# A change to a kernel

A Trainium2 kernel in Tile for eight cores. Each change is traced through the code before it is run; then its result is given, and at the end why.

## The inputs

From the reference program:

~~~python
kernel_name = 'mk_metaformer_d1_conv_nchw96_cbf418'
~~~

The reference program's inputs, by name, type and shape, before any split over the cores:

~~~text
x: bfloat16 [4, 96, 256, 256]
L0_conv_Wv: bfloat16 [96, 96]
L0_conv_bv: bfloat16 [96]
L0_conv_Wqk: bfloat16 [192, 96]
L0_conv_bqk: bfloat16 [192]
L0_conv_Wm1: bfloat16 [2, 256]
L0_conv_bm1: bfloat16 [256]
L0_conv_Wm2: bfloat16 [256, 3]
L0_conv_bm2: bfloat16 [3]
L0_conv_Wdw: bfloat16 [96, 1, 5, 5]
L0_conv_bdw: bfloat16 [96]
L0_conv_Wp: bfloat16 [96, 96]
L0_conv_bp: bfloat16 [96]
L0_ffn_W1: bfloat16 [384, 96]
L0_ffn_b1: bfloat16 [384]
L0_ffn_W2: bfloat16 [96, 384]
L0_ffn_b2: bfloat16 [96]
~~~

## The kernel

This version passes the check below.

~~~python
import numpy as np
import concourse.bass as bass
from concourse import mybir
from concourse.kernels.custom_comms.mesh import tile_mesh_allgather_device
from concourse.replica_groups import get_cc_xor_peer_info
BF = mybir.dt.bfloat16
F16 = mybir.dt.float16
F32 = mybir.dt.float32
I16 = mybir.dt.int16
I32 = mybir.dt.int32
ALU = mybir.AluOpType
ACT = mybir.ActivationFunctionType
AX = mybir.AxisListType
C = 96
HID = 384
NB = 16
T = 2048
SCALE = 32.0 ** -0.5
CHUNKS = [(s,) for s in range(16)]
EARLY = {"x", "sqa", "vc", "q", "k", "vt", "P", "am", "av", "ar", "rf", "rbf", "Rb"}
BOUNDS = (float(np.exp(38.0)), float(np.exp(30.0)), 40.0)
MAGIC = 1.5 * 2.0 ** 31
def input_shard_spec():
    return {"x": (("core_a", "core_b"), None, None, None)}
def _consts():
    ident = np.eye(128, dtype=np.float32)
    d = -(np.arange(15) - 7).astype(np.float32)
    v = np.sign(d) * np.log1p(np.abs(d))
    rel = np.stack([np.repeat(v, 15), np.tile(v, 15)]).astype(np.float32)
    p = np.arange(128)
    my, mx, w2 = (p % 64) // 8, p % 8, p // 64
    n = np.arange(64)
    ny, nx = n // 8, n % 8
    same_c = ((mx[:, None] < 4) == (nx[None] < 4)) | (w2[:, None] == 0)
    same_r = (my[:, None] < 4) == (ny[None] < 4)
    sel = np.zeros((128, 16, 32), np.float32)
    for j in range(16):
        sel[p, j, 2 * j + w2] = 1.0
    flags = np.zeros((2, 128), np.float32)
    flags[1] = 1.0
    return ident, rel, same_c.astype(np.float32), (~same_r).astype(np.float32), sel, flags
def kernel(tc, ins, outs):
    nc = tc.nc
    out = outs[0]
    x = ins["x"]
    hh = nc.sync.partition_id() % 2
    hh = nc.sync.snap(hh)
    ident_c, rel_c, samec_c, diffr_c, sel_c, flags_c = _consts()
    d_ident = nc.inline_tensor(ident_c, name="c_ident")
    d_rel = nc.inline_tensor(rel_c, name="c_rel")
    d_samec = nc.inline_tensor(samec_c, name="c_samec")
    d_diffr = nc.inline_tensor(diffr_c, name="c_diffr")
    d_sel = nc.inline_tensor(sel_c.reshape(128, 512), name="c_sel")
    d_flags = nc.inline_tensor(flags_c, name="c_flags")
    from contextlib import ExitStack
    es = ExitStack()
    with es:
        cp = es.enter_context(tc.tile_pool(name="consts", bufs=1))
        pp = es.enter_context(tc.tile_pool(name="psum", bufs=1, space=bass.MemoryType.PSUM))
        dp = es.enter_context(tc.tile_pool(name="dram", bufs=1, space=bass.MemoryType.DRAM))
        def W(shape, dt, tag, bufs=1):
            return (pools.get("guarded") or (wpb if tag in EARLY else pools["late"])).tile(shape, dt, name=tag, tag=tag, bufs=bufs)
        def PS(tag=None, bufs=None, shape=(128, 512), dt=F32):
            n = int(np.prod(shape[1:]))
            v = pp.tile([128, 512 if dt == F32 else 1024], dt, name="bank", tag="bank", bufs=8)[:shape[0], :n]
            if len(shape) == 3:
                v = v.rearrange("p (a b) -> p a b", b=shape[2])
            return v
        ident = cp.tile([128, 128], BF, name="ident")
        idf16 = cp.tile([128, 128], F16, name="idf16")
        sel = cp.tile([128, 16, 32], BF, name="sel")
        flag = cp.tile([128, 1], F32, name="flag")
        nflag = cp.tile([128, 1], F32, name="nflag")
        ones = cp.tile([128, 1], BF, name="ones")
        pools = {}
        es2 = es.enter_context(ExitStack())
        wpb = es2.enter_context(tc.tile_pool(name="early", bufs=1))
        def load_rows(dst, i0, n):
            xi = x[0]
            if i0 + n <= 126:
                nc.sync.dma_start(dst, xi[:, bass.ds(hh * 128 + (2 + i0), n), :])
            elif i0 >= 126:
                nc.sync.dma_start(dst, xi[:, bass.ds(hh * (-128) + (128 + i0 - 126), n), :])
            else:
                k = 126 - i0
                load_rows(dst[:, 0:k], i0, k)
                load_rows(dst[:, k:n], 126, n - k)
        first_x = {}
        for s_ in range(2):
            first_x[s_] = W([C, T], BF, "x", 3)
            load_rows(first_x[s_][:].rearrange("c (r w) -> c r w", w=256), 2 + 8 * s_, 8)
        stage_pool = tc.tile_pool(name="stage", bufs=1)
        sp = stage_pool.__enter__()
        idst = sp.tile([128, 128], F32, name="idst")
        nc.sync.dma_start(idst[:], d_ident[:, :])
        nc.vector.tensor_copy(ident[:], idst[:])
        nc.vector.tensor_copy(idf16[:], idst[:])
        nc.vector.memset(ones[:], 1.0)
        nc.sync.dma_start(flag[:], d_flags[bass.ds(hh, 1), :].rearrange("a p -> p a"))
        nc.vector.tensor_scalar(nflag[:], flag[:], -1.0, 1.0, op0=ALU.mult, op1=ALU.add)
        gacc = cp.tile([128, NB, 6], F32, name="gacc")
        gmax = cp.tile([C, 64], F32, name="gmax")
        gval = cp.tile([128, 3], F32, name="gval")
        glim = cp.tile([128, 3], F32, name="glim")
        gbit = cp.tile([128, 3], BF, name="gbit")
        gmine = cp.tile([1, 16], F32, name="gmine")
        gall = cp.tile([1, 8, 16], F32, name="gall")
        gsum = cp.tile([1, 1], F32, name="gsum")
        gint = cp.tile([1, 1], I32, name="gint")
        nc.gpsimd.memset(gmax[:], 0.0)
        nc.gpsimd.memset(gval[:], 0.0)
        nc.gpsimd.memset(gmine[:], 0.0)
        for i, b in enumerate(BOUNDS):
            nc.gpsimd.memset(glim[:, i:i + 1], b)
        relt = sp.tile([2, 225], F32, name="relt")
        nc.sync.dma_start(relt[:], d_rel[:, :])
        wm1r = sp.tile([2, 256], BF, name="wm1r")
        nc.sync.dma_start(wm1r[:], ins["L0_conv_Wm1"][:, :])
        wm1 = sp.tile([2, 256], F32, name="wm1")
        nc.vector.tensor_copy(wm1[:], wm1r[:])
        bm1r = sp.tile([128, 2], BF, name="bm1r")
        nc.sync.dma_start(bm1r[:], ins["L0_conv_bm1"][:].rearrange("(i p) -> p i", p=128))
        bm1 = sp.tile([128, 2], F32, name="bm1")
        nc.vector.tensor_copy(bm1[:], bm1r[:])
        wm2r = sp.tile([128, 2, 3], BF, name="wm2r")
        nc.sync.dma_start(wm2r[:], ins["L0_conv_Wm2"][:, :].rearrange("(i p) h -> p i h", p=128))
        wm2 = sp.tile([128, 2, 3], F16, name="wm2")
        nc.vector.tensor_copy(wm2[:], wm2r[:])
        bm2r = sp.tile([128, 3], BF, name="bm2r")
        nc.sync.dma_start(bm2r[:], ins["L0_conv_bm2"][:].partition_broadcast(128))
        hid = sp.tile([128, 2, 15, 15], F32, name="hid")
        for i in range(2):
            ps = PS(shape=(128, 225))
            nc.tensor.matmul(ps[:], wm1[:, i * 128:(i + 1) * 128], relt[:], start=True, stop=True)
            nc.scalar.activation(hid[:, i].rearrange("p a b -> p (a b)"), ps[:], ACT.Relu, bias=bm1[:, i:i + 1])
        mc = sp.tile([128, 64], F32, name="mc")
        mr_ = sp.tile([128, 64], F32, name="mr_")
        nc.sync.dma_start(mc[:], d_samec[:, :])
        nc.sync.dma_start(mr_[:], d_diffr[:, :])
        wT = {}
        for nm, key, bkey, r0 in (("q", "L0_conv_Wqk", "L0_conv_bqk", 0), ("k", "L0_conv_Wqk", "L0_conv_bqk", 96), ("v", "L0_conv_Wv", "L0_conv_bv", 0)):
            raw = sp.tile([C, C], BF, name="raw" + nm)
            nc.sync.dma_start(raw[:], ins[key][r0:r0 + C, :])
            s = sp.tile([C, 1], F32, name="rs" + nm)
            nc.vector.tensor_reduce(s[:], raw[:], AX.X, ALU.add)
            nc.vector.tensor_scalar(s[:], s[:], -1.0 / C, None, op0=ALU.mult)
            cen = sp.tile([C, C], F16, name="cen" + nm)
            nc.vector.tensor_scalar(cen[:], raw[:], s[:, 0:1], None, op0=ALU.add)
            ps = PS(shape=(C, C))
            nc.tensor.matmul(ps[:], cen[:], idf16[:C, :C], start=True, stop=True)
            w = cp.tile([128, C], F16, name="wT" + nm)
            nc.vector.memset(w[C:128, :], 0.0)
            nc.vector.tensor_copy(w[:C, :], ps[:])
            br = sp.tile([C + 1, C], BF, name="br" + nm)
            nc.sync.dma_start(br[C:C + 1, :], ins[bkey][r0:r0 + C].rearrange("(a o) -> a o", a=1))
            nc.vector.tensor_copy(w[C:C + 1, :], br[C:C + 1, :])
            wT[nm] = w
        rawp = sp.tile([C, C], BF, name="rawp")
        nc.sync.dma_start(rawp[:], ins["L0_conv_Wp"][:, :])
        ps = PS(shape=(C, C))
        nc.tensor.matmul(ps[:], rawp[:], ident[:C, :C], start=True, stop=True)
        wpT = cp.tile([128, C], BF, name="wpT")
        nc.vector.memset(wpT[C:128, :], 0.0)
        nc.vector.tensor_copy(wpT[:C, :], ps[:])
        bdw = sp.tile([C, 1], BF, name="bdw")
        nc.sync.dma_start(bdw[:], ins["L0_conv_bdw"][:].rearrange("(o a) -> o a", a=1))
        bpr = sp.tile([C, 1], BF, name="bpr")
        nc.sync.dma_start(bpr[:], ins["L0_conv_bp"][:].rearrange("(o a) -> o a", a=1))
        ps = PS(shape=(C, 1))
        nc.tensor.matmul(ps[:], wpT[:C, :], bdw[:], start=True, stop=True)
        cvec = cp.tile([C, 1], F32, name="cvec")
        nc.vector.tensor_tensor(cvec[:], ps[:], bpr[:], op=ALU.add)
        h8 = sp.tile([128, 2, 2, 8, 15, 8], F16, name="h8")
        for b0 in range(8):
            nc.vector.tensor_copy(h8[:, 0, :, b0], hid[:, :, :, b0:b0 + 8])
            nc.vector.tensor_tensor(h8[:, 1, :, b0], hid[:, :, :, b0:b0 + 8], h8[:, 0, :, b0], op=ALU.subtract)
        w1T = cp.tile([128, HID], F16, name="w1T")
        w2T = cp.tile([128, 3, C], F16, name="w2T")
        b1 = cp.tile([128, 3], F32, name="b1")
        b2 = cp.tile([C, 1], F32, name="b2")
        w1r = [sp.tile([128, C], BF, name="w1r%d" % i) for i in range(3)]
        for i in range(3):
            nc.sync.dma_start(w1r[i][:], ins["L0_ffn_W1"][i * 128:(i + 1) * 128, :])
        w2r = sp.tile([C, HID], BF, name="w2r")
        nc.sync.dma_start(w2r[:], ins["L0_ffn_W2"][:, :])
        b1r = sp.tile([128, 3], BF, name="b1r")
        nc.sync.dma_start(b1r[:], ins["L0_ffn_b1"][:].rearrange("(i p) -> p i", p=128))
        b2r = sp.tile([C, 1], BF, name="b2r")
        nc.sync.dma_start(b2r[:], ins["L0_ffn_b2"][:].rearrange("(p a) -> p a", a=1))
        def ffn_weights():
            def q_mul_tile(dst_f16, src):
                nc.vector.tensor_copy(dst_f16, src)
                nc.vector.tensor_scalar(dst_f16.bitcast(I16), dst_f16.bitcast(I16), MAGIC, MAGIC, op0=ALU.add, op1=ALU.subtract)
            nc.vector.memset(w1T[C:128, :], 0.0)
            for i in range(3):
                rq = sp.tile([128, C], F16, name="w1q%d" % i)
                q_mul_tile(rq[:], w1r[i][:])
                ps = PS(shape=(C, 128), dt=F16)
                nc.tensor.transpose(ps[:], rq[:], idf16[:])
                nc.vector.tensor_copy(w1T[:C, i * 128:(i + 1) * 128], ps[:])
            rq = sp.tile([C, HID], F16, name="w2q")
            q_mul_tile(rq[:], w2r[:])
            for i in range(3):
                ps = PS(shape=(128, C), dt=F16)
                nc.tensor.transpose(ps[:], rq[:, i * 128:(i + 1) * 128], idf16[:C, :C])
                nc.vector.tensor_copy(w2T[:, i, :], ps[:])
            b1h = sp.tile([128, 4], F16, name="b1h")
            nc.vector.tensor_copy(b1h[:, 0:3], b1r[:])
            nc.vector.tensor_copy(b1h[:C, 3:4], b2r[:])
            nc.vector.tensor_scalar(b1h[:, 0:3].bitcast(I16), b1h[:, 0:3].bitcast(I16), MAGIC, MAGIC, op0=ALU.add, op1=ALU.subtract)
            nc.vector.tensor_scalar(b1h[:C, 3:4].bitcast(I16), b1h[:C, 3:4].bitcast(I16), MAGIC, MAGIC, op0=ALU.add, op1=ALU.subtract)
            nc.vector.tensor_copy(b1[:], b1h[:, 0:3])
            nc.vector.tensor_copy(b2[:], b1h[:C, 3:4])
        EB = cp.tile([128, 4, 3, 64], BF, name="EB")
        bias_ps = []
        def bias_sums(n0, n1):
            if n0 == 0:
                bias_ps.append(PS(shape=(64, 64, 3)))
            psb = bias_ps[0]
            for n in range(n0, n1):
                ny, nx = n // 8, n % 8
                for i in range(4):
                    nc.tensor.matmul(psb[:, n, :], h8[:, i // 2, i % 2, 7 - nx, 7 - ny:15 - ny, :].rearrange("p a b -> p (a b)"), wm2[:, i % 2, :], start=(i == 0), stop=(i == 3))
        def bias_table():
            psb = bias_ps[0]
            bsum = sp.tile([128, 64, 3], F32, name="bsum")
            nc.vector.tensor_tensor(bsum[:64], psb[:], bm2r[:64].unsqueeze(1).to_broadcast([64, 64, 3]), op=ALU.add)
            psb = PS(shape=(128, 64, 3))
            nc.tensor.matmul(psb[64:128].rearrange("p n h -> p (n h)"), idst[:64, :64], bsum[:64].rearrange("p n h -> p (n h)"), start=True, stop=True)
            nc.vector.tensor_copy(bsum[64:128], psb[64:128])
            bh = sp.tile([128, 3, 64], F32, name="bh")
            bt3 = sp.tile([128, 3, 64], F32, name="bt3")
            lbs = [sp.tile([128, 3, 64], F32, name="lb%d" % i) for i in range(3)]
            rowf = sp.tile([128, 64], F32, name="rowf")
            nc.vector.tensor_scalar(rowf[:], mr_[:], flag[:, 0:1], None, op0=ALU.mult)
            nc.vector.tensor_scalar(rowf[:], rowf[:], -1.0, 1.0, op0=ALU.mult, op1=ALU.add)
            nc.vector.tensor_copy(bh[:], bsum[:].rearrange("p n h -> p h n"))
            b3 = [128, 3, 64]
            nc.vector.tensor_reduce(gval[:, 2:3], bh[:].rearrange("p h n -> p (h n)"), AX.X, ALU.max)
            nc.sync.dma_start(LBd[:, 0], bh[:])
            both = sp.tile([128, 64], F32, name="both")
            nc.vector.tensor_tensor(both[:], mc[:], rowf[:], op=ALU.mult)
            nc.scalar.activation(EB[:, 0].rearrange("p h n -> p (h n)"), bh[:].rearrange("p h n -> p (h n)"), ACT.Exp)
            for i, m_ in ((1, mc), (2, rowf), (3, both)):
                nc.vector.tensor_scalar(m_[:], m_[:], 100.0, -100.0, op0=ALU.mult, op1=ALU.add)
                bt3 = lbs[i - 1]
                nc.vector.tensor_tensor(bt3[:], bh[:], m_[:].unsqueeze(1).to_broadcast(b3), op=ALU.add)
                nc.sync.dma_start(LBd[:, i], bt3[:])
                nc.scalar.activation(EB[:, i].rearrange("p h n -> p (h n)"), bt3[:].rearrange("p h n -> p (h n)"), ACT.Exp)
        sels = sp.tile([128, 16, 32], F32, name="sels")
        nc.sync.dma_start(sels[:].rearrange("p a b -> p (a b)"), d_sel[:, :])
        nc.vector.tensor_copy(sel[:], sels[:])
        wdr = sp.tile([C, 5, 5], BF, name="wdr")
        nc.sync.dma_start(wdr[:].rearrange("c a b -> c (a b)"), ins["L0_conv_Wdw"][:, 0, :, :].rearrange("c a b -> c (a b)"))
        Z = [dp.tile([C, 3, 20, 2, 32], BF, name="Zd%d" % i) for i in range(2)]
        def put_z(i, w):
            wi = sp.tile([C, 3, 20, 2, 16, 2], BF, name="wi%d" % i)
            for t in range(3):
                for par in range(2):
                    for q in range(2):
                        nc.vector.tensor_copy(wi[:, t, :, par, :, q], w[:, 5 - 2 * t - par + q])
            nc.sync.dma_start(Z[i][:].rearrange("c t r p s -> c (t r p s)"), wi[:].rearrange("c t r p s q -> c (t r p s q)"))
        wz = sp.tile([C, 7, 20, 16], BF, name="wz")
        wf = wz[:].rearrange("c d r s -> c d (r s)")
        nc.vector.memset(wz[:], 0.0)
        for dx in range(5):
            for dy in range(5):
                d = 5 - dx
                o = 16 * dy
                nc.vector.tensor_copy(wf[:, d, o:o + 15 * 17 + 1:17], wdr[:, dy, dx:dx + 1].to_broadcast([C, 16]))
        put_z(0, wz)
        CW = cp.tile([128, 3, 32, 128], BF, name="CWt")
        def load_cw(zt, r0, r1, g0=0, g1=32):
            for c_ in range(3):
                for t in range(3):
                    src = zt[:, t, r0:r1].rearrange("(g c) r p s -> c (r p) g s", c=3)[c_]
                    nc.sync.dma_start(CW[c_ * 40 + 2 * r0:c_ * 40 + 2 * r1, t, g0:g1, c_ * 32:c_ * 32 + 32], src[:, g0:g1])
        def late_taps():
            wl = sp.tile([C, 7, 20, 16], BF, name="wl")
            nc.vector.tensor_copy(wl[:].rearrange("c d r s -> c (d r s)"), wz[:].rearrange("c d r s -> c (d r s)"))
            for (r, s) in ((14, 10), (14, 11), (15, 11), (12, 12), (13, 12), (13, 13)):
                nc.vector.tensor_scalar(wl[:, :, r, s], wl[:, :, r, s], nflag[:C, 0:1], None, op0=ALU.mult)
            wfl = sp.tile([C, 5, 5], F32, name="wfl")
            nc.vector.tensor_scalar(wfl[:], wdr[:], flag[:C, 0:1], None, op0=ALU.mult)
            for (r, s, dy) in ((12, 10, 4), (11, 11, 4), (12, 11, 3), (15, 12, 1), (16, 12, 0), (15, 13, 0)):
                for dx in range(5):
                    d = 5 - dx
                    nc.vector.tensor_tensor(wl[:, d, r, s:s + 1], wl[:, d, r, s:s + 1], wfl[:, dy, dx:dx + 1], op=ALU.add)
            put_z(1, wl)
            stage_pool.__exit__(None, None, None)
            pools["late"] = es2.enter_context(tc.tile_pool(name="late", bufs=1, reuse_waits="tile"))
        LBd = dp.tile([128, 4, 3, 64], F32, name="LBd")
        Vd = dp.tile([C, 132, 2, 130], BF, name="Vd")
        CVd = [dp.tile([C, 16, 2, 128], BF, name="CVd%d" % u) for u in range(8)]
        Rd = [dp.tile([C, 64], BF, name="Rd%d" % s) for s in range(16)]
        every = [nc.dram_tensor("every%d" % c, [8, C, len(bs) * T], BF) for c, bs in enumerate(CHUNKS)]
        mhalf = cp.tile([128, 16], F32, name="mhalf")
        nc.vector.memset(mhalf[:], -0.5)
        xs_t = [cp.tile([128, T], F16, name="xs%d" % i) for i in range(2)]
        ao_t = [cp.tile([128, 8, 256], BF, name="ao%d" % i) for i in range(5)]
        cv_t = [cp.tile([128, 8, 2, 128], BF, name="cv%d" % i) for i in range(2)]
        xe = sp.tile([128, 1024], F16, name="xe")
        tt_t = [cp.tile([128, T], F16, name="tt%d" % i) for i in range(2)]
        ts_t = [cp.tile([128, 128], F16, name="ts%d" % i) for i in range(2)]
        ta_t = [cp.tile([128, 128], F16, name="ta%d" % i) for i in range(2)]
        te = sp.tile([128, 128], F16, name="te")
        pick = cp.tile([128, 16, C], F16, name="pick")
        nc.vector.tensor_copy(pick[:], idf16[:, 0:16].unsqueeze(2).to_broadcast([128, 16, C]))
        for t_ in ts_t + ta_t + [te]:
            nc.gpsimd.memset(t_[:], 0.0)
        xc_t = [cp.tile([C, 512], F16, name="xc%d" % i) for i in range(2)]
        ci_t = cp.tile([128, 32, 130], BF, name="ci")
        for t_ in xs_t + [xe]:
            nc.gpsimd.memset(t_[C:128, :].bitcast(F32), 0.0)
            nc.gpsimd.memset(t_[C:C + 1, :], 1.0)
        def clear_pads(part):
            if part == 0:
                nc.gpsimd.memset(CW[:].rearrange("p a b c -> p (a b c)").bitcast(F32), 0.0)
                nc.gpsimd.memset(ci_t[96:128].rearrange("p a b -> p (a b)").bitcast(F32), 0.0)
            if part == 1:
                for t_ in ao_t:
                    nc.gpsimd.memset(t_[C:128].rearrange("p a b -> p (a b)").bitcast(F32), 0.0)
            if part == 2:
                for t_ in cv_t:
                    nc.gpsimd.memset(t_[C:128].rearrange("p a b c -> p (a b c)").bitcast(F32), 0.0)
                for t_ in tt_t:
                    nc.gpsimd.memset(t_[C:128, :].bitcast(F32), 0.0)
        cen = cp.tile([C, C], F16, name="cen")
        nc.vector.tensor_scalar(cen[:], idf16[:C, :C], 1.0 / C, None, op0=ALU.subtract)
        def evac(e, o, i):
            if e == "v":
                nc.vector.tensor_copy(o, i)
            else:
                nc.scalar.activation(o, i, ACT.Copy)
        class Stats:
            def __init__(self, xt, sq, nch, eps, ts, tag):
                self.__dict__.update(xt=xt, sq=sq, nch=nch, eps=eps, ts=ts, tag=tag)
            def mm(self):
                self.st = st = PS(shape=(128, 2, self.nch))
                for c in range(self.nch):
                    sl = slice(c * 128, (c + 1) * 128)
                    nc.tensor.matmul(st[:, 0, c:c + 1], self.xt[:, sl], ones[:C, :], start=True, stop=True)
                    nc.tensor.matmul(st[:, 1, c:c + 1], self.sq[:, sl], ones[:C, :], start=True, stop=True)
            def small(self):
                nch, tag, st = self.nch, self.tag, self.st
                m = W([128, 16], F32, tag + "m", 2)
                v = W([128, 16], F32, tag + "v", 2)
                self.rr = rr = W([128, 32], F16, tag + "r", 2)
                nc.vector.tensor_scalar(m[:, :nch], st[:, 0, :], 1.0 / C, None, op0=ALU.mult)
                nc.vector.tensor_tensor(v[:, :nch], m[:, :nch], m[:, :nch], op=ALU.mult)
                nc.vector.scalar_tensor_tensor(v[:, :nch], st[:, 1, :], 1.0 / C, v[:, :nch], op0=ALU.mult, op1=ALU.subtract)
                nc.vector.tensor_scalar(v[:, :nch], v[:, :nch], 0.0, self.eps, op0=ALU.max, op1=ALU.add)
                nc.gpsimd.tensor_tensor(rr[:, :nch], v[:, :nch], mhalf[:, :nch], op=ALU.pow)
            def fin(self):
                k = self.nch
                tp = PS(shape=(32, 128), dt=F16)
                nc.tensor.transpose(tp[:k, :], self.rr[:, :k], idf16[:])
                nc.vector.tensor_copy(self.ts[:k, :], tp[:k, :])
            def spread(self, k):
                pr = PS(shape=(C, 512))
                for c in range(4):
                    nc.tensor.matmul(pr[:, c * 128:(c + 1) * 128], pick[:, 4 * k + c, :], self.ts[:], start=True, stop=True)
                return pr
        def vtile():
            vc = W([C, 2216], BF, "vc", 1)
            def view(o):
                return vc[:, o:o + 2080].rearrange("c (r q i) -> c r q i", q=2, i=130)
            return vc, view
        def v_store(vc, view, n, dst_rows):
            nc.gpsimd.tensor_copy(view(0)[:, :n, :, 1:3], view(129)[:, :n, :, 0:2])
            v = view(0)
            nc.gpsimd.tensor_copy(v[:, :n, 0, 0:1], v[:, :n, 0, 2:3])
            nc.gpsimd.tensor_copy(v[:, :n, 1, 0:1], v[:, :n, 1, 1:2])
            nc.gpsimd.tensor_copy(v[:, :n, 0, 129:130], v[:, :n, 0, 128:129])
            nc.gpsimd.tensor_copy(v[:, :n, 1, 129:130], v[:, :n, 1, 127:128])
            for (i0, k0, m) in dst_rows:
                nc.gpsimd.dma_start(Vd[:, i0:i0 + m].rearrange("c r q i -> c (r q i)"), vc[:, k0 * 260:(k0 + m) * 260])
        class Ln1:
            def __init__(self, loads, nrows, ts, xs):
                self.n = nrows * 256
                self.ts, self.xs, self.nrows = ts, xs, nrows
                if "guarded" not in pools and loads[0][1] - 2 in (0, 8):
                    self.xt = first_x[(loads[0][1] - 2) // 8]
                    return
                self.xt = W([C, T], BF, "x", 3)
                xv = self.xt[:, :self.n].rearrange("c (r w) -> c r w", w=256)
                for (k, i0, m) in loads:
                    load_rows(xv[:, k:k + m], i0, m)
            def square(self):
                sq = W([C, T], BF, "sqa", 1)
                nc.gpsimd.tensor_tensor(sq[:, :self.n], self.xt[:, :self.n], self.xt[:, :self.n], op=ALU.mult)
                self.st = Stats(self.xt, sq, self.n // 128, 1e-6, self.ts, "a")
            def apply(self):
                n = self.n
                x3 = self.xt[:, :n].rearrange("c (r w) -> c r w", w=256)
                o3 = self.xs[:C, :n].rearrange("c (w r x) -> c r w x", w=32, x=8)
                def win(a):
                    return a[:, :, 4:252].rearrange("c r (w x) -> c r w x", x=8)
                for k in range(n // 512):
                    r3 = self.st.spread(k)[:].rearrange("c (r w) -> c r w", w=256)
                    xk, ok = x3[:, 2 * k:2 * k + 2], o3[:, 2 * k:2 * k + 2]
                    nc.vector.tensor_tensor(ok[:, :, 0:31, :], win(xk), win(r3), op=ALU.mult)
                    nc.vector.tensor_tensor(ok[:, :, 31, 0:4], xk[:, :, 252:256], r3[:, :, 252:256], op=ALU.mult)
                    nc.vector.tensor_tensor(ok[:, :, 31, 4:8], xk[:, :, 0:4], r3[:, :, 0:4], op=ALU.mult)
                    yield
        class Edge(Ln1):
            def __init__(self):
                Ln1.__init__(self, ((0, 0, 2), (2, 130, 2)), 4, te, xe)
            def v(self):
                vc, view = vtile()
                for k in range(2):
                    ps = PS(shape=(C, 512))
                    nc.tensor.matmul(ps[:].rearrange("c (r w x) -> c r w x", r=2, x=8), wT["v"][:], self.xs[:, 0:1024].rearrange("c (w r x) -> c r w x", w=32, x=8)[:, 2 * k:2 * k + 2], start=True, stop=True)
                    evac("a", view(3)[:, 2 * k:2 * k + 2, :, 0:128].rearrange("c r q i -> c r i q"), ps[:].rearrange("c (r i q) -> c r i q", r=2, q=2))
                v_store(vc, view, 4, ((0, 0, 2), (130, 2, 2)))
        class Band(Ln1):
            def __init__(self, s):
                self.s = s
                self.qkt = [None, None]
                Ln1.__init__(self, ((0, 2 + 8 * s, 8),), 8, ta_t[s % 2], xs_t[s % 2])
            def qk(self, hf):
                qk = self.qkt[hf] = {}
                for nm in ("q", "k"):
                    t_ = W([C, 1024], BF, nm, 2)
                    for e in range(2):
                        ps = PS(shape=(C, 512))
                        nc.tensor.matmul(ps[:], wT[nm][:], self.xs[:, hf * 1024 + e * 512:hf * 1024 + (e + 1) * 512], start=True, stop=True)
                        evac("a", t_[:, e * 512:(e + 1) * 512], ps[:])
                        yield
                    qk[nm] = t_
            def vpoly(self):
                xw = self.xs[:].rearrange("c (w r x) -> c r w x", w=32, x=8)
                vc, view = vtile()
                for k in range(4):
                    ps = PS(shape=(C, 512))
                    nc.tensor.matmul(ps[:].rearrange("c (r w x) -> c r w x", r=2, x=8), wT["v"][:], xw[:, 2 * k:2 * k + 2], start=True, stop=True)
                    evac("a", view(3)[:, 2 * k:2 * k + 2, :, 0:128].rearrange("c r q i -> c r i q"), ps[:].rearrange("c (r i q) -> c r i q", r=2, q=2))
                    yield
                v_store(vc, view, 8, ((2 + 8 * self.s, 0, 8),))
            def vtok(self):
                self.vt = vt = W([128, 16, C], BF, "vt", 2)
                for j0 in range(0, 16, 5):
                    nj = min(5, 16 - j0)
                    ps = PS(shape=(128, 5, C))
                    for j in range(nj):
                        nc.tensor.matmul(ps[:, j, :], self.xs[:, (j0 + j) * 128:(j0 + j + 1) * 128], wT["v"][:], start=True, stop=True)
                    evac("v", vt[:, j0:j0 + nj, :], ps[:, :nj, :])
                    yield
            def scores(self, hf):
                if hf == 0:
                    self.P = W([128, 3, 16, 64], BF, "P", 2)
                P, qk = self.P, self.qkt[hf]
                sps = [PS("s", 3, shape=(128, 8, 64)) for _ in range(3)]
                for j in range(8):
                    if j == 4:
                        yield
                    for w2 in range(2):
                        c0 = (2 * j + w2) * 64
                        for h in range(3):
                            nc.tensor.matmul(sps[h][w2 * 64:(w2 + 1) * 64, j, :], qk["k"][32 * h:32 * h + 32, c0:c0 + 64],
                                             qk["q"][32 * h:32 * h + 32, c0:c0 + 64], start=True, stop=True)
                for h in range(3):
                    nc.scalar.activation(P[:, h, hf * 8:hf * 8 + 8, :], sps[h][:], ACT.Exp, scale=SCALE, accum_out=gacc[:, self.s, hf * 3 + h:hf * 3 + h + 1])
                    e0 = 2 if self.s == NB - 1 else 0
                    nj = 8 if hf == 0 else 7
                    p1 = P[:, h, hf * 8:hf * 8 + nj, :]
                    nc.vector.tensor_tensor(p1, p1, EB[:, e0, h, :].unsqueeze(1).to_broadcast([128, nj, 64]), op=ALU.mult)
                    if hf == 1:
                        p2 = P[:, h, 15, :]
                        nc.vector.tensor_tensor(p2, p2, EB[:, e0 + 1, h, :], op=ALU.mult)
                yield
            def sums(self):
                P, s = self.P, self.s
                Rp = PS("pv", 2, shape=(C, 64))
                for j in range(16):
                    for h in range(3):
                        nc.tensor.matmul(Rp[32 * h:32 * h + 32, :], sel[:, j, :], P[:, h, j, :], start=(j == 0), stop=(j == 15), tile_position=(0, 32 * h))
                rf = W([C, 64], F32, "rf", 2)
                nc.vector.reciprocal(rf[:], Rp[:])
                nc.vector.tensor_tensor(gmax[:], gmax[:], rf[:], op=ALU.max)
                rbf = W([C, 64], BF, "rbf", 2)
                nc.vector.tensor_copy(rbf[:], rf[:])
                nc.sync.dma_start(Rd[s][:, :], rbf[:])
                self.Rb = Rb = W([C, 32, 64], BF, "Rb", 2)
                nc.sync.dma_start(Rb[:].rearrange("p a b -> p (a b)"), Rd[s][:, :].rearrange("(h w) n -> h (w n)", h=3).unsqueeze(1).to_broadcast([3, 32, T]))
            def guarded_scores(self, hf):
                if hf == 0:
                    self.P = W([128, 3, 16, 64], BF, "P", 2)
                    self.Rb = W([C, 32, 64], BF, "Rb", 2)
                    nc.gpsimd.memset(self.Rb[:], 1.0)
                P, qk = self.P, self.qkt[hf]
                e0 = 2 if self.s == NB - 1 else 0
                for h in range(3):
                    ps = PS(shape=(128, 8, 64))
                    for j in range(8):
                        for w2 in range(2):
                            c0 = (2 * j + w2) * 64
                            nc.tensor.matmul(ps[w2 * 64:(w2 + 1) * 64, j, :], qk["q"][32 * h:32 * h + 32, c0:c0 + 64],
                                             qk["k"][32 * h:32 * h + 32, c0:c0 + 64], start=True, stop=True)
                    t_ = W([128, 8, 64], F32, "gt", 2)
                    for (j0, j1, e) in ((0, 8, e0),) if hf == 0 else ((0, 7, e0), (7, 8, e0 + 1)):
                        nc.vector.scalar_tensor_tensor(t_[:, j0:j1], ps[:, j0:j1], SCALE, lbt[:, e, h, :].unsqueeze(1).to_broadcast([128, j1 - j0, 64]), op0=ALU.mult, op1=ALU.add)
                    mx = W([128, 8], F32, "gm", 2)
                    nc.vector.tensor_reduce(mx[:], t_[:], AX.X, ALU.max)
                    nc.vector.tensor_tensor(t_[:], t_[:], mx[:].unsqueeze(2).to_broadcast([128, 8, 64]), op=ALU.subtract)
                    nc.scalar.activation(t_[:], t_[:], ACT.Exp)
                    sm = W([128, 8], F32, "gs", 2)
                    nc.vector.tensor_reduce(sm[:], t_[:], AX.X, ALU.add)
                    nc.vector.reciprocal(sm[:], sm[:])
                    p_ = W([128, 8, 64], BF, "gp", 2)
                    nc.vector.tensor_tensor(p_[:], t_[:], sm[:].unsqueeze(2).to_broadcast([128, 8, 64]), op=ALU.mult)
                    ps = PS(shape=(128, 8, 64))
                    for j in range(8):
                        for w2 in range(2):
                            b = slice(w2 * 64, (w2 + 1) * 64)
                            nc.tensor.matmul(ps[b, j, :], p_[b, j, :], ident[b, b], start=True, stop=True, tile_position=(w2 * 64, w2 * 64))
                    evac("a", P[:, h, hf * 8:hf * 8 + 8, :], ps[:])
            def pv(self, hf):
                P, vt, Rb = self.P, self.vt, self.Rb
                self.ao = ao_t[self.s % 5]
                ao = self.ao[:C]
                for _ in range(1):
                    u = [PS("pv", 2, shape=(C, 8, 64)) for _ in range(2)]
                    for j in range(8):
                        if j == 4:
                            yield
                        jj = hf * 8 + j
                        for w2 in range(2):
                            for h in range(3):
                                nc.tensor.matmul(u[w2][32 * h:32 * h + 32, j, :], vt[w2 * 64:(w2 + 1) * 64, jj, 32 * h:32 * h + 32],
                                                 P[w2 * 64:(w2 + 1) * 64, h, jj, :], start=True, stop=True, tile_position=(w2 * 64, 32 * h))
                    yield
                    for w2 in range(2):
                        x0 = hf * 128 + w2 * 8 + 4
                        nj = 7 if (hf == 1 and w2 == 1) else 8
                        rb = Rb[:].rearrange("c (a t) n -> c a t n", t=2)[:, hf * 8:hf * 8 + 8, w2, :]
                        uu = u[w2][:]
                        uv = uu.rearrange("c j (r x) -> c j r x", x=8)
                        rv = rb.rearrange("c j (r x) -> c j r x", x=8)
                        ap0 = ao[:, :, x0:x0 + 8]
                        oap = bass.AP(ap0.tensor, ap0.offset, [list(ap0.ap[0]), [16, nj], list(ap0.ap[1]), list(ap0.ap[2])])
                        nc.vector.tensor_tensor(oap, uv[:, 0:nj], rv[:, 0:nj], op=ALU.mult)
                        if nj == 7:
                            u7 = uu[:, 7, :].rearrange("c (r x) -> c r x", x=8)
                            r7 = rb[:, 7, :].rearrange("c (r x) -> c r x", x=8)
                            nc.vector.tensor_tensor(ao[:, :, 252:256], u7[:, :, 0:4], r7[:, :, 0:4], op=ALU.mult)
                            nc.vector.tensor_tensor(ao[:, :, 0:4], u7[:, :, 4:8], r7[:, :, 4:8], op=ALU.mult)
            def proj_load(self):
                s = self.s
                self.cv = cv_t[self.s % 2]
                cv = self.cv[:C]
                u, r0 = s // 2, (s % 2) * 8
                nc.sync.dma_start(cv.rearrange("c r q i -> c (r q i)"), CVd[u][:, r0:r0 + 8].rearrange("c r q i -> c (r q i)"))
            def res_load(self):
                s = self.s
                self.xr = xr = W([C, T], BF, "xr", 2)
                load_rows(xr[:].rearrange("c (r w) -> c r w", w=256), 2 + 8 * s, 8)
            def proj(self):
                ao, cv, xr = self.ao, self.cv, self.xr
                self.x1 = x1 = W([C, T], F16, "x1", 4)
                for k in range(4):
                    ps = PS(shape=(C, 512))
                    nc.tensor.matmul(ps[:], wpT[:], ao[:, 2 * k:2 * k + 2, :].rearrange("c r w -> c (r w)"), start=True, stop=False)
                    nc.tensor.matmul(ps[:].rearrange("c (r i q) -> c r i q", r=2, q=2), wpT[:], cv[:, 2 * k:2 * k + 2].rearrange("c r q i -> c r i q"), start=False, stop=True)
                    sl = slice(k * 512, (k + 1) * 512)
                    nc.vector.scalar_tensor_tensor(x1[:, sl], ps[:], cvec[:, 0:1], xr[:, sl], op0=ALU.add, op1=ALU.add)
                    yield
                sq = W([C, T], BF, "sqb", 2)
                nc.gpsimd.tensor_tensor(sq[:], x1[:], x1[:], op=ALU.mult)
                self.st2 = Stats(x1, sq, 16, 1e-5, ts_t[self.s % 2], "b")
            def fin2(self):
                self.st2.fin()
            def ln2(self):
                x1 = self.x1
                self.tt = tt_t[self.s % 2]
                tt = self.tt[:C]
                for k in range(4):
                    sl = slice(k * 512, (k + 1) * 512)
                    ps = PS(shape=(C, 512))
                    pr = self.st2.spread(k)
                    nc.tensor.matmul(ps[:], cen[:], x1[:, sl], start=True, stop=True)
                    x1c = xc_t[k % 2]
                    nc.scalar.activation(x1c[:], pr[:], ACT.Copy)
                    nc.vector.tensor_tensor(tt[:, sl], ps[:], x1c[:], op=ALU.mult)
                    yield
                nc.vector.tensor_scalar(tt.bitcast(I16), tt.bitcast(I16), MAGIC, MAGIC, op0=ALU.add, op1=ALU.subtract)
                self.y = [None, None]
            def ffn1(self, k):
                self.y[k] = y = W([128, 3, 1024], F16, "y", 2)
                for i in range(3):
                    for e in range(2):
                        sl = slice(k * 1024 + e * 512, k * 1024 + (e + 1) * 512)
                        ps = PS(shape=(128, 512))
                        nc.tensor.matmul(ps[:], w1T[:, i * 128:(i + 1) * 128], self.tt[:, sl], start=True, stop=True)
                        evac("a", y[:, i, e * 512:(e + 1) * 512], ps[:])
                        yield
                    nc.vector.tensor_scalar(y[:, i], y[:, i], b1[:, i:i + 1], 0.0, op0=ALU.add, op1=ALU.max)
                    nc.vector.tensor_scalar(y[:, i].bitcast(I16), y[:, i].bitcast(I16), MAGIC, MAGIC, op0=ALU.add, op1=ALU.subtract)
            def ffn2(self, k):
                if k == 0:
                    self.z = W([C, T], F16, "z", 1)
                y, z, x1 = self.y[k], self.z, self.x1
                for e in range(2):
                    ps = PS(shape=(C, 512))
                    for i in range(3):
                        nc.tensor.matmul(ps[:], w2T[:, i, :], y[:, i, e * 512:(e + 1) * 512], start=(i == 0), stop=(i == 2))
                    evac("a", z[:, k * 1024 + e * 512:k * 1024 + (e + 1) * 512], ps[:])
                    yield
                if k == 1:
                    nc.vector.tensor_scalar(z[:], z[:], b2[:, 0:1], None, op0=ALU.add)
                    ob = x1[:].bitcast(BF)
                    (nc.vector if self.s >= 10 else nc.gpsimd).tensor_tensor(ob, x1[:], z[:], op=ALU.add)
                    if "guarded" in pools:
                        nc.sync.dma_start(again[:, self.s * T:(self.s + 1) * T], ob)
                    else:
                        nc.gpsimd.dma_start(out[0, :, 4 + 8 * self.s:12 + 8 * self.s, :].rearrange("c r w -> c (r w)"), ob)
        cvs = {}
        def conv_load(u):
            for c_ in range(3):
                src = Vd[:, 16 * u:16 * u + 20].rearrange("(g c) r q i -> c (r q) g i", c=3)[c_]
                nc.sync.dma_start(ci_t[c_ * 40:c_ * 40 + 40, :, :], src)
        def conv(u, g0, g1):
            for g4 in range(g0, g1):
                hf = g4 // 4
                if g4 % 4 == 0:
                    cvs[u] = W([C, 16, 128], BF, "co", 3)
                co = cvs[u]
                ps = PS(shape=(128, 4, 128))
                for gg in range(4):
                    g = g4 * 4 + gg
                    for t in range(3):
                        nc.tensor.matmul(ps[:, gg, :], CW[:, t, g, :], ci_t[:, g, t:t + 128], start=(t == 0), stop=(t == 2))
                    if gg == 1:
                        yield
                evac("a", co[:, g4 % 4 * 4:g4 % 4 * 4 + 4, :], ps[:C])
                if g4 % 4 == 3:
                    for c_ in range(3):
                        dst = CVd[u][:].rearrange("(g c) r q i -> c (r q) g i", c=3)[c_]
                        nc.sync.dma_start(dst[:, hf * 16:hf * 16 + 16], co[c_ * 32:c_ * 32 + 32, :, :])
                yield
        bands = {}
        def B(s):
            return bands.get(s)
        def run(*gens):
            gens = [g for g in gens if g is not None]
            while gens:
                for g in list(gens):
                    try:
                        next(g)
                    except StopIteration:
                        gens.remove(g)
        def proj_step(p):
            return 15 if p == 12 else 16 if p > 12 else p + 4
        def ffn_step(p):
            return 17 if p > 12 else proj_step(p) + 1
        def conv_parts(t):
            if t >= 14:
                return [(t - 8, 0, 8)] if t < 16 else []
            u, odd = (t - 2) // 2, t % 2
            return [(u, 4 * odd, 4 * odd + 4)] if 0 <= u < 7 else []
        def step(t):
            b0, b1_, b2_ = B(t), B(t + 1), B(t + 2)
            bps = [bands[p] for p in range(NB) if proj_step(p) == t]
            bfs = [bands[p] for p in range(NB) if ffn_step(p) == t]
            more, bfs = bfs[1:], bfs[:1]
            nbs = [bands[p] for p in range(NB - 1) if proj_step(p) == t + 1]
            pieces = [(u, g, g + 1) for (u, g0, g1) in conv_parts(t) for g in range(g0, g1)]
            per = len(pieces) // 4
            def cv(k):
                return seq(*[conv(*a) for a in pieces[per * k:per * (k + 1)]])
            def seq(*gens):
                for g in gens:
                    if g is not None:
                        yield from g
            def of(b, f, *a):
                return getattr(b, f)(*a) if b else None
            def each(bs, f, *a):
                return seq(*[getattr(b, f)(*a) for b in bs])
            if 0 <= t + 3 < NB and not B(t + 3):
                bands[t + 3] = Band(t + 3)
            run(of(b1_, "qk", 0), cv(0))
            for b in bfs:
                b.fin2()
            if b2_:
                b2_.st.mm()
                b2_.st.small()
            if t == -1:
                clear_pads(0)
                bias_sums(24, 64)
            hook(t, 0)
            run(of(b1_, "vpoly"), each(bps, "proj"))
            for b in nbs:
                b.res_load()
            hook(t, 1)
            if t == -1:
                bias_table()
            run(of(b1_, "scores", 0), each(bfs, "ln2"))
            if t == -2:
                bias_sums(0, 24)
            if b2_:
                b2_.st.fin()
            hook(t, 2)
            run(of(b1_, "qk", 1), of(b1_, "vtok"), cv(1))
            if t == 14:
                load_cw(Z[1], 11, 17, 0, 16)
            hook(t, 3)
            run(each(bfs, "ffn1", 0), seq(cv(2), cv(3)), of(b2_, "apply"))
            if t % 2 and 0 <= t - 1 <= 13:
                conv_load((t - 1) // 2)
            if t == 14:
                conv_load(7)
            for b in bps:
                b.st2.mm()
            hook(t, 4)
            run(of(b1_, "scores", 1), of(b0, "pv", 0))
            for b in bps:
                b.st2.small()
            hook(t, 5)
            run(each(bfs, "ffn1", 1), each(bfs, "ffn2", 0))
            if B(t + 3):
                B(t + 3).square()
            hook(t, 6)
            run(of(b0, "pv", 1))
            for b in nbs:
                b.proj_load()
            if b1_:
                b1_.sums()
            hook(t, 7)
            run(each(bfs, "ffn2", 1))
            if t == 14:
                load_cw(Z[1], 11, 17, 16, 32)
        def last_steps():
            b10, b11, b12, b13, b14, b15 = [bands[p] for p in range(10, 16)]
            def stats(b):
                b.st2.mm()
                b.st2.small()
            def parts(c, *ks):
                for k in ks:
                    for i in (2 * k, 2 * k + 1):
                        comm([], [c], i)
            def cv(g0, g1):
                yield from conv(7, g0, g1)
            comm([9], [], 0)
            run(b11.proj())
            b10.fin2()
            parts(8, 2)
            run(b10.ln2(), b12.proj())
            for b in (b13, b14):
                b.res_load()
            b13.proj_load()
            parts(8, 3)
            run(b10.ffn1(0), b15.pv(0))
            stats(b11)
            run(b10.ffn1(1), b15.pv(1))
            b11.fin2()
            stats(b12)
            parts(9, 0, 1)
            run(b10.ffn2(0), cv(0, 2))
            b12.fin2()
            run(b11.ln2(), cv(2, 5))
            flag_send()
            parts(9, 2, 3)
            run(b10.ffn2(1), cv(5, 8))
            b14.proj_load()
            comm([10], [], 0)
            run(b11.ffn1(0), b13.proj())
            b15.res_load()
            b15.proj_load()
            run(b11.ffn1(1), b12.ln2())
            stats(b13)
            parts(10, 0, 1)
            run(b11.ffn2(0), b14.proj())
            b13.fin2()
            run(b11.ffn2(1), b12.ffn1(0))
            stats(b14)
            comm([11], [], 0)
            parts(10, 2, 3)
            run(b12.ffn1(1), b13.ln2())
            b14.fin2()
            parts(11, 0, 1)
            run(b12.ffn2(0), b13.ffn1(0), b15.proj())
            run(b12.ffn2(1), b14.ln2())
            stats(b15)
            comm([12], [], 0)
            parts(11, 2, 3)
            run(b13.ffn1(1))
            b15.fin2()
            parts(12, 0, 1)
            run(b13.ffn2(0), b14.ffn1(0))
            run(b13.ffn2(1), b15.ln2())
            comm([13], [], 0)
            parts(12, 2, 3)
            run(b14.ffn1(1))
            parts(13, 0, 1)
            run(b14.ffn2(0), b15.ffn1(0))
            run(b14.ffn2(1))
            comm([14], [], 0)
            parts(13, 2, 3)
            run(b15.ffn1(1))
            parts(14, 0, 1)
            run(b15.ffn2(0))
            run(b15.ffn2(1))
            comm([15], [], 0)
            parts(14, 2, 3)
        def store(c, r):
            n, r0 = len(CHUNKS[c]) * 8, 132 * (r % 2) + 4 * (1 - r % 2) + 8 * CHUNKS[c][0]
            m = min(n, 256 - r0)
            for (a, k0, k1) in ((r0, 0, m), (0, m, n)):
                if k1 > k0:
                    nc.gpsimd.dma_start(out[r // 2, :, a:a + k1 - k0, :].rearrange("c r w -> c (r w)"), every[c][r][:, k0 * 256:k1 * 256])
        entered = []
        def comm(sends, recvs, piece):
            if not sends and not recvs:
                return
            for arm in tc.SwitchCoreId([mybir.EngineType.Pool], n=128):
                r = arm.logical % 8
                if r == 0:
                    if not entered:
                        cc.wait_entry_barrier(synchronizes=[every[0][:, :, :]])
                    for c in recvs:
                        if piece == 0:
                            cc.wait_inc(cc.sems[c], 80, acquire=[every[c][:, :, :]])
                        if piece:
                            store(c, piece)
                for c in sends:
                    if r:
                        p = get_cc_xor_peer_info(arm.logical, r)
                        cc.remote_dma(every[c][r], bands[c].x1[:].bitcast(BF), remote_sem=cc.sems[c], pid=p.peer_pid,
                                      routing_id=p.peer_routing_id, dma_engine_mask=p.peer_dma_mask)
            entered.append(1)
        def hook(t, piece):
            sends = [p for p in range(NB) if ffn_step(p) + 1 == t] if piece == 0 else []
            recvs = [p for p in range(NB) if ffn_step(p) + 2 - piece // 4 == t]
            comm(sends, recvs, (piece + 4) % 8)
        def flag_send():
            nc.vector.tensor_reduce(gval[:, 0:1], gacc[:].rearrange("p a b -> p (a b)"), AX.X, ALU.max)
            nc.vector.tensor_reduce(gval[:C, 1:2], gmax[:], AX.X, ALU.max)
            nc.vector.tensor_tensor(gbit[:], gval[:], glim[:], op=ALU.is_gt)
            ps = PS(shape=(1, 3))
            nc.tensor.matmul(ps[:], ones[:], gbit[:], start=True, stop=True)
            nc.vector.tensor_copy(gmine[:, 0:3], ps[:])
            cc.remote_dma_broadcast_einops(gall[:], gmine[:], remote_sem=cc.sems[16], repeat="R p f -> S p R f")
        def flag_read():
            cc.wait_inc(cc.sems[16], 16, acquire=[gall[:]])
            nc.vector.tensor_reduce(gsum[:], gall[:].rearrange("p a b -> p (a b)"), AX.X, ALU.add)
            nc.vector.tensor_copy(gint[:], gsum[:])
            return nc.values_load(gint[:, :], min_val=0, max_val=128 * 3 * 8, skip_runtime_bounds_check_because="a count of at most 128 * 3 * 8 flags")
        with tc.collective(replica_groups=[list(range(8))], sems=len(CHUNKS) + 1, shared_outs=[e[:, :, :] for e in every] + [gall[:]]) as cc:
            with tc.manual_schedule(engines={mybir.EngineType.PE, mybir.EngineType.Activation, mybir.EngineType.DVE, mybir.EngineType.Pool, mybir.EngineType.SP}):
                for t in range(-3, NB - 1):
                    step(t)
                    if t == -3:
                        bands[1] = Band(1)
                    if t == -2:
                        ed = Edge()
                    if t == -1:
                        load_cw(Z[0], 0, 20)
                        ed.square()
                        clear_pads(1)
                    if t == 0:
                        ed.st.mm()
                        ed.st.small()
                        ed.st.fin()
                        run(ed.apply())
                        ed.v()
                        clear_pads(2)
                        ffn_weights()
                        late_taps()
                last_steps()
                unsafe = flag_read()
                for c in (15,):
                    for k in range(8):
                        comm([], [c], k)
        es2.close()
        again = dp.tile([C, NB * T], BF, name="again")
        again_all = dp.tile([8, C, NB * T], BF, name="again_all")
        with tc.If(unsafe != 0):
            with tc.tile_pool(name="guarded", bufs=1) as gpool:
                pools["guarded"] = gpool
                lbt = gpool.tile([128, 4, 3, 64], F32, name="lbt")
                for w2 in range(2):
                    for i in range(4):
                        for h in range(3):
                            nc.sync.dma_start(lbt[w2 * 64:(w2 + 1) * 64, i, h, :], LBd[w2 * 64:(w2 + 1) * 64, i, h, :].rearrange("m n -> n m"))
                for s_ in range(NB):
                    b = Band(s_)
                    b.square()
                    b.st.mm()
                    b.st.small()
                    b.st.fin()
                    run(b.apply())
                    run(b.vtok())
                    for hf in range(2):
                        run(b.qk(hf))
                        b.guarded_scores(hf)
                        run(b.pv(hf))
                    b.proj_load()
                    b.res_load()
                    run(b.proj())
                    b.st2.mm()
                    b.st2.small()
                    b.fin2()
                    run(b.ln2())
                    for k in range(2):
                        run(b.ffn1(k))
                        run(b.ffn2(k))
                tile_mesh_allgather_device(tc, again_all[:], again[:], replica_groups=[list(range(8))])
                for r in range(8):
                    r0 = 4 + 128 * (r % 2)
                    m = min(128, 256 - r0)
                    for (a, k0, k1) in ((r0, 0, m), (0, m, 128)):
                        if k1 > k0:
                            nc.sync.dma_start(out[r // 2, :, a:a + k1 - k0, :].rearrange("c r w -> c (r w)"), again_all[r][:, k0 * 256:k1 * 256])
~~~

## The check

Each version is built for the chip and then run in the instruction-level simulator with its race detector on. The run must end, and the outputs must be finite and agree with the reference within bounds. A version can fail by a data race, a semaphore race, a deadlock, NaN or inf, wrong values, a read of memory that it has not written, or a refusal by the build. The simulator fills memory that was never written with NaN and refuses most reads of bytes that still belong to an earlier tile. Tile gives a tile its slot at its first write; tiles of one tag take their slots in the order in which the code first writes them, while other ready work may be reordered; a deadlock over slots is found when the kernel is built. The race detector takes semaphore waits and drains, with what follows from them, as order. Queue order serves between TensorE's matmuls and transposes, except in the row-tile case below; on another engine it does not order a compute instruction's write after an earlier compute instruction's read, whatever the distance. It also counts as data races, when nothing orders them, two engines on one PSUM bank and 32-partition quadrant, reads included; two matmuls from different row tiles of one tiling mode into one bank and quadrant; and two Pool instructions in which different Q7 cores both read or both write the same 16 partitions, the cores being counted from each operand's start partition. A wait on an engine's compute instruction covers its earlier compute instructions. Most reads of SBUF or PSUM bytes last written under another tensor's name are refused, padding included.

## Change 1, to the kernel above

~~~diff
--- before.py
+++ after.py
@@ -639,6 +639,7 @@
                         nc.sync.dma_start(dst[:, hf * 16:hf * 16 + 16], co[c_ * 32:c_ * 32 + 32, :, :])
                 yield
         bands = {}
+        edge = []
         def B(s):
             return bands.get(s)
         def run(*gens):
@@ -687,6 +688,11 @@
             if t == -1:
                 clear_pads(0)
                 bias_sums(24, 64)
+            if t == 0:
+                edge[0].square()
+            if t == 1:
+                edge[0].st.mm()
+                edge[0].st.small()
             hook(t, 0)
             run(of(b1_, "vpoly"), each(bps, "proj"))
             for b in nbs:
@@ -699,12 +705,16 @@
                 bias_sums(0, 24)
             if b2_:
                 b2_.st.fin()
+            if t == 1:
+                edge[0].st.fin()
             hook(t, 2)
             run(of(b1_, "qk", 1), of(b1_, "vtok"), cv(1))
             if t == 14:
                 load_cw(Z[1], 11, 17, 0, 16)
             hook(t, 3)
-            run(each(bfs, "ffn1", 0), seq(cv(2), cv(3)), of(b2_, "apply"))
+            run(each(bfs, "ffn1", 0), seq(cv(2), cv(3)), of(b2_, "apply"), edge[0].apply() if t == 1 else None)
+            if t == 1:
+                edge[0].v()
             if t % 2 and 0 <= t - 1 <= 13:
                 conv_load((t - 1) // 2)
             if t == 14:
@@ -852,17 +862,11 @@
                     if t == -3:
                         bands[1] = Band(1)
                     if t == -2:
-                        ed = Edge()
+                        edge.append(Edge())
                     if t == -1:
                         load_cw(Z[0], 0, 20)
-                        ed.square()
+                    if t == 1:
                         clear_pads(1)
-                    if t == 0:
-                        ed.st.mm()
-                        ed.st.small()
-                        ed.st.fin()
-                        run(ed.apply())
-                        ed.v()
                         clear_pads(2)
                         ffn_weights()
                         late_taps()
~~~

### Trace

1. The hunks in order.
 - `edge = []`: a Python list that replaces the local name `ed`.
 - In `step`, after `b2_.st.mm()`/`small()`: at t=0 `edge[0].square()` (Pool; tag "sqa", bufs 1; reads the Edge's "x" tile). At t=1 `edge[0].st.mm()` and `.small()` (PE, one "bank" tile, tags "am", "av", "ar", bufs 2).
 - After `b2_.st.fin()`: at t=1 the Edge's `fin` (PE, DVE, tile `te`).
 - In the `ffn1` run: the Edge's `apply()` runs beside band 3's. After it comes `edge[0].v()` (tag "vc", bufs 1; Vd rows 0-1 and 130-131), just before `conv_load(0)`.
 - In the outer loop: Edge is appended after step -2. `square` leaves the slot after step -1. `clear_pads(1)`, `clear_pads(2)`, `ffn_weights` and `late_taps` now follow step 1.

2. Name check. `edge.append(Edge())` runs after step(-2), and `edge[0]` is first used in step(0). In `run(..., edge[0].apply() if t == 1 else None)` the index is evaluated only at t=1, and `run` drops None. The name is sound.

3. Does Vd hold every row that `conv_load(0)` reads? It reads `Vd[:, 0:20]`. Rows 2-9 come from band 0's `vpoly` (t=-1), 10-17 from band 1 (t=0), and 18-25 from band 2 (t=1, earlier in the step). Rows 0-1 come from `((0, 0, 2), (130, 2, 2))` in `Edge.v`, which the code calls immediately before `conv_load((t - 1) // 2)`. All rows are written first under the name Vd, and Tile tracks the DRAM dependency. That closes it.

4. Are the pads still cleared in time? The full 128 partitions of `ao` are first read in `proj`, and `proj_step(0)` = 4. `cv_t` is read there too, and `tt_t` is read by `ffn1` at step 5. Clearing after step 1 precedes all three. `pv` at t=0 and t=1 writes only `ao_t[...][:C]`, while the memset covers partitions 96-127, so nothing is overwritten.

5. Is `pools["late"]` needed before the end of step 1? Step 1 takes tags "q", "k", "vc", "vt", "P", "rf", "rbf", "Rb", "x", "sqa", "am", "av" and "ar", all in EARLY. "co" comes from `conv`: `conv_parts(1)` gives u = (1-2)//2 = -1, so no piece; t=2 gives u=0. "xr" first appears at t=3. Creating the pool after step 1 is early enough. The stage tiles `te` and `xe` are used by the Edge in step 1, before `stage_pool.__exit__`. `w1T`, `w2T`, `b1` and `b2` are first read at step 5. No fault here.

6. Slots of "x", bufs 3. First writes in order: first_x[0], first_x[1], Edge, Band 2 (t=-1), Band 3 (t=0), Band 4 (t=1). When Band 4 loads, the unfinished holders are the Edge and Band 3. Band 2's tile had its last read in `apply` at t=0, so its slot can come free. Even if Band 4 were to take the Edge's slot, the wait would sit on the SP load, and nothing that the Edge's `apply` needs is issued later on SP. By itself this makes no cycle.

7. Slots of "sqa", bufs 1. The line is `sq = W([C, T], BF, "sqa", 1)`, written by a Pool `tensor_tensor` and read by `self.sq[:, sl]` in `Stats.mm` on PE. The old order of writes and reads:
 - t=-3 square(0); t=-2 mm(0), square(1); t=-1 mm(1), square(2).
 - After step -1, square(Edge) waits for mm(2) of step 0.
 - End of step 0, square(3) waits for mm(Edge), which followed step 0.
 - Step 1: mm(3).
 So PE met mm(2), mm(Edge), mm(3), the same order as the squares 2, Edge, 3. Each slot reuse waited on a PE group that lay ahead of the next reader.

8. The new order, run by hand.
 - Step 0: `b2_` is band 2, so mm(2) comes first. Then `if t == 0: edge[0].square()` takes the single slot once mm(2) has read it.
 - End of step 0: `B(t + 3).square()` is square(3). It needs the same slot, so Pool waits until the Edge's sqa has been read by mm(Edge).
 - Step 1: `b2_` = B(3), so `b2_.st.mm()` is called first, and only afterwards `if t == 1: edge[0].st.mm()`.
 So the squares go 2, Edge, 3, while the PE groups go 2, 3, Edge.

9. Does this close into a cycle? mm(3) begins with c=0: a matmul on `self.xt`, then one on `self.sq`, which is band 3's sqa. That second matmul waits for square(3) on Pool. Square(3) waits for the release of the Edge's sqa. That release needs the 16 matmuls of mm(Edge) (1024 columns give nch = 8, two each), of which 8 read the sqa. They stand behind mm(3) on PE. So PE waits on Pool, and Pool waits on a later PE instruction.

10. Could something break the ring? A second slot would, but the tag has bufs 1. Could PE take mm(Edge) ahead of mm(3)? The loop sits in `tc.manual_schedule(engines={mybir.EngineType.PE, ...})`, whose list holds both PE and Pool, so both keep the code's order. On the chip, the Trainium skill's TensorE page states that matmuls stay in program order and that only weight loads are pulled ahead. Could the Edge's sqa be written second instead? Tiles of one tag get their first writes in code order, and the Edge's square at t=0 precedes square(3) at the end of that step. Neither exit is open.

11. Other places, briefly. "vc" with bufs 1 is written by band 2's `vpoly` and then by the Edge; its readers are Pool copies and Pool-issued stores in the same order, so no inversion arises. "ar" with bufs 2: band 3's rr and the Edge's rr are alive together and are read by `fin` in the same order, which two slots hold. The PSUM "bank" tag has 8 slots: st(3) and st(Edge) are read by `small` soon after their matmuls. During the widened run, each of the two `apply` generators takes one bank per turn and its multiplies release it. Nothing there stops before the ring in step 9.

12. Weighing. The moved pads, the late pool, the Vd rows and the "x" slots hold. The single-slot tag "sqa" has a write order of Edge, band 3 against a PE read order of band 3, Edge. With both engines held to code order, the wait is certain on every schedule and is met before any value could be checked. The forecast is a deadlock over the "sqa" slot, most likely reported when the kernel is built. The remaining doubt is how strictly the manual schedule keeps PE's order, since its implementation is not printed.

Verdict before the run: it deadlocks (chance of passing: 6 in 100).

### Result

The version deadlocked.

~~~text
concourse.bass_interp.DeadlockException: Deadlock detected!
Tile sqa_1411 (needed by I-1412, InstTensorTensor from kernel.py::391) is waiting for a slot of tag 'sqa' (without tag= or offset=, a tile's tag is its name) of pool 'early' (bufs=1); all of that tag's slots are held by sqa_1146.
If the tiles on a line above must be live at the same time, raise bufs= for their tag or give some of them another tag.
Core 0, ins I-1542, InstMatmult from kernel.py::343 deadlocked waiting for instruction I-1412, InstTensorTensor from kernel.py::391 to complete in instruction I-1542
Core 0, ins I-1543, InstMatmult from kernel.py::342 deadlocked waiting for instruction I-1542, InstMatmult from kernel.py::343 to start in instruction I-1543
Core 0, ins I-1544, InstMatmult from kernel.py::343 deadlocked waiting for instruction I-1412, InstTensorTensor from kernel.py::391 to complete in instruction I-1544
Core 0, ins I-1544, InstMatmult from kernel.py::343 deadlocked waiting for instruction I-1542, InstMatmult from kernel.py::343 to start in instruction I-1544
Core 0, ins I-1544, InstMatmult from kernel.py::343 deadlocked waiting for instruction I-1543, InstMatmult from kernel.py::342 to start in instruction I-1544
Core 0, ins I-1545, InstMatmult from kernel.py::342 deadlocked waiting for instruction I-1544, InstMatmult from kernel.py::343 to start in instruction I-1545
Core 0, ins I-1545, InstMatmult from kernel.py::342 deadlocked waiting for instruction I-1543, InstMatmult from kernel.py::342 to start in instruction I-1545
Core 0, ins I-1546, InstMatmult from kernel.py::343 deadlocked waiting for instruction I-1542, InstMatmu
~~~

## Trying a fix

Step 9 found this ring. The message's `sqa_1411`, needed by I-1412, is band 3's square; `sqa_1146`, the holder, is the Edge's. I-1542 is the matmul on line 343 that waits for I-1412. The Edge's statistics matmuls have to precede band 3's on PE. The message is cut.

~~~diff
--- before.py
+++ after.py
@@ -683,4 +683,7 @@
             for b in bfs:
                 b.fin2()
+            if t == 1:
+                edge[0].st.mm()
+                edge[0].st.small()
             if b2_:
                 b2_.st.mm()
@@ -691,7 +694,4 @@
             if t == 0:
                 edge[0].square()
-            if t == 1:
-                edge[0].st.mm()
-                edge[0].st.small()
             hook(t, 0)
             run(of(b1_, "vpoly"), each(bps, "proj"))
~~~

Squares and PE groups now both run 2, Edge, 3, so square(3) waits only for matmuls ahead of its own readers. The tags "am", "av" and "ar" are taken in the order Edge, band 3; two slots hold both until the two `fin` calls, and band 2's were released in step 0. No tile is added. The remaining risk is a second fault hidden behind the deadlock, such as stage space reused right before "co" at step 2; its waits all point backwards, so it weighs little. Chance of passing: 90 in 100.

The patched version passed the check.

The run confirms that the order Edge, band 3 on TensorE ends the deadlock and that no second fault lay behind it in the check; the patched version was not run on a chip. The patch cures the fault and adds no wait beyond the need: the Edge's `mm` and `small` stay in step 1, now before band 3's. Moving `edge[0].square()` behind `B(t + 3).square()` would also align the orders, but that is untried.

## Why change 1 failed

The rule comes from the code and the message: on engines listed in `tc.manual_schedule`, the readers of a one-slot tag that share an engine must be issued in the order of its writers. Before the change, `ed.square()` ran after step -1 and `ed.st.mm()` after step 0. That placed both the Edge's write and its read between those of bands 2 and 3. The change left the write there and moved the read behind band 3's.

On a chip. The build stops while the instructions are being ordered, so no program exists and nothing reaches a chip.

The trace in hindsight. The forecast was right: steps 8 and 9 decided it, and both hold. Step 10 rested on behaviour of the builder that is not printed, namely that the manual schedule keeps PE in code order, and step 12 left that as its doubt. The result settles it for this case, since PE could otherwise have taken mm(Edge) ahead of mm(3) and freed the slot.

What steps 3, 4, 6 and 11 say of the Vd rows, the pads, "x", "vc", "ar" and the banks was left untested by the failing version, because its build stopped first. The patched version keeps the moved pads and the Edge's `fin`, `apply` and `v` where the change put them, and passes with them.

To carry over. When a change moves the writer or the reader of a tile under a schedule that keeps code order, list the writes and the reads of its tag across the neighbouring steps. Check that no read that must free a slot stands, on its engine, behind an instruction that waits for the next tile in that slot; with one slot and one reading engine, the reads must go in the sequence of the writes.
